# A change to a kernel

A Trainium2 kernel in raw Bass. Each change is traced through the code before it is run; then its result is given, and at the end why.

## The inputs

From the reference program:

~~~python
kernel_name = 'mk_recurrent_d2_jaxref_r8_5f2796'
~~~

The reference program's inputs, by name, type and shape:

~~~text
L0_attn_x: float32 [8, 512, 128]
L0_attn_down_w: float32 [128, 64]
L0_attn_down_b: float32 [64]
L0_attn_up_w: float32 [64, 128]
L0_attn_up_b: float32 [128]
L0_attn_norm1_w: float32 [64]
L0_attn_norm2_w: float32 [128]
L0_attn_qkv1_w: float32 [32, 96]
L0_attn_qkv1_b: float32 [96]
L0_attn_proj1_w: float32 [32, 32]
L0_attn_proj1_b: float32 [32]
L0_attn_rpb1: float32 [19, 8]
L0_attn_qkv2_w: float32 [32, 96]
L0_attn_qkv2_b: float32 [96]
L0_attn_proj2_w: float32 [32, 32]
L0_attn_proj2_b: float32 [32]
L0_attn_rpb2: float32 [39, 8]
L0_attn_ffn_w1: float32 [128, 256]
L0_attn_ffn_b1: float32 [256]
L0_attn_ffn_w2: float32 [256, 128]
L0_attn_ffn_b2: float32 [128]
L0_ffn_gate_w: float32 [8, 128]
L0_ffn_gate_b: float32 [8]
L0_ffn_w1: float32 [8, 256, 128]
L0_ffn_b1: float32 [8, 256]
L0_ffn_w3: float32 [8, 256, 128]
L0_ffn_b3: float32 [8, 256]
L0_ffn_w2: float32 [8, 128, 128]
L0_ffn_b2: float32 [8, 128]
L0_ffn_sw1: float32 [256, 128]
L0_ffn_sb1: float32 [256]
L0_ffn_sw3: float32 [256, 128]
L0_ffn_sb3: float32 [256]
L0_ffn_sw2: float32 [128, 128]
L0_ffn_sb2: float32 [128]
L1_attn_wq: float32 [128, 128]
L1_attn_wk: float32 [128, 128]
L1_attn_wv: float32 [128, 128]
L1_attn_wo: float32 [128, 128]
L1_attn_pope_bias: float32 [16, 8]
L1_ffn_ln_weight: float32 [128]
L1_ffn_router_w: float32 [128, 8]
L1_ffn_w1: float32 [8, 128, 352]
L1_ffn_w3: float32 [8, 128, 352]
L1_ffn_w2: float32 [8, 352, 128]
~~~

## The kernel

This version passes the check below. Parts that the changes do not touch are left out, as marked.

~~~python
from contextlib import ExitStack
import numpy as np
import concourse.bass as bass
from concourse import mybir
F32 = mybir.dt.float32
F32R = mybir.dt.float32r
I32 = mybir.dt.int32
ALU = mybir.AluOpType
ACT = mybir.ActivationFunctionType
AX = mybir.AxisListType
B, T, D = 8, 512, 128
NT = T // 128
TILES = B * NT
E = 8
WIN = (10, 20)
# ... lines 16 to 33 left out
BLK = 512
# ... lines 35 to 46 left out
MROW = 62
# ... lines 48 to 57 left out
def plan0(engine):
    out = []
    for s in range(B + 4):
        for what, b in (("stats", s), ("norm", s - 1), ("down", s - 2), ("raw", s - 3), ("squares", s - 3), ("xi", s - 4)):
            if 0 <= b < B:
                out.append((what, b))
    out.append(("ready",))
    period, step, start = (MOVED["plan"][w] for w in ("period", "step", "start"))
    moved, timed = MOVED.get(engine, {}), []
    def put(at, *items):
        for item in items:
            kind = item[0::2] if item[0] in ("window", "qk", "tail", "pair", "gate", "less", "even") else item[0]
            timed.append((at + moved.get(kind, 0), item))
# ... lines 71 to 81 left out
        for what, at in PIECE_AT.items():
# ... lines 83 to 90 left out
        at = start + step * k
# ... lines 92 to 100 left out
def plan1(engine):
# ... lines 102 to 105 left out
    def embed(at, b):
        for n, par in enumerate((2, 3, 0, 1)):
            put(at + n, ("qk", b, par), ("qkev", b, par))
        for n, which in enumerate((1, 0)):
            put(at + 4 + n, ("exp", b, which))
            put(at + 6 + n, ("ln", b, which))
        put(at + 8, ("mag", b))
        put(at + 10, ("hilo", b))
    for b in range(1, B):
        at = 1 if b == 1 else STEP1 * b - 1
# ... lines 116 to 120 left out
        put(at + 4, ("logits", b), ("logitsev", b), ("hout", b))
    for n in range(ROUTE_PARTS):
        put(ROUTE_AT + n, ("route", n))
    for n in range(2 * TILES):
        put(SEND_AT + n, ("send", n))
    embed(6, 1)
    put(5, ("v", 1), ("vev", 1))
    put(16, ("stack", 2))
    for b in range(2, B):
        embed(32 * b - 20, b)
        put(32 * b - 9, ("v", b), ("vev", b))
    for u in range(3, UNITS):
        put(16 * u - 9, ("stack", u))
    for u in range(UNITS):
        put(16 * u + 16, ("turn", u), ("minus", u))
        for g in range(2):
            at = LEAD + 16 * u + 9 + 8 * g
            put(at, ("oe", 2 * u + g))
            put(at + 1, ("oq", 2 * u + g), ("ot", 2 * u + g))
            if u % 2 and g:
                put(at + 3, ("out", u // 2), ("outev", u // 2))
                put(at + 5, ("wo", u // 2), ("woev", u // 2))
    for j in range(2):
        put(BLOCKS_AT - 9, ("up", j), ("w2", j))
    for j in range(2):
        put(BLOCKS_AT - 1, ("rows", j))
    for b in range(B - 1):
        at = max(BLOCKS_AT + 1 + 8 * b, LEAD + 32 * b + 41)
        put(at, ("get1", b))
        put(at + 5, ("sum1", b))
        put(at + 6, ("mix1", b))
# ... lines 152 to 158 stand in the diff
        n, items = f - LEAD, []
        if 2 * f < STEPS * UNITS:
            items += [("max", s // STEPS, s % STEPS) for s in (2 * f, 2 * f + 1)]
        if 0 <= n < 16 * UNITS:
            items.append(("scores", n // 16, n % 16))
        if n % 2 and 1 <= n // 2 <= 8 * UNITS:
            items.append(("pv", n // 2 - 1))
        for i, item in enumerate(items + slots[f]):
            kind = item[0] + "_first" if item[0] != "max" and f < BLOCKS_AT else item[0]
            timed.append((f + i / 64 + moved.get(kind, 0), item))
    timed += [(BLOCKS_AT - 0.005, item) for item in blocks_plan()]
    return out + [item for _, item in sorted(timed, key=lambda t: t[0])] + [("get1", B - 1), ("sum1", B - 1), ("mix1", B - 1)]
def blocks_plan():
    out = [("xs", 0), ("xrl", 0), ("rows", 2), ("xs", 1), ("xrl", 1), ("rows", 3)]
    for q in range(PARTS + 2):
        j, c = divmod(q, NCH)
        if q < PARTS:
            out += [("h1", q), ("h3", q), ("prod", q)]
            if c == NCH - 1 and j + 2 < NBLK:
                out.append(("up", j + 2))
        if q >= 2:
            out.append(("down", q - 2))
            if (q - 2) % NCH == NCH - 1:
                k = (q - 2) // NCH
                if k + 2 < NBLK:
                    out.append(("w2", k + 2))
                out.append(("yev", k))
                if k + 2 < NBLK:
                    out += [("xs", k + 2), ("xrl", k + 2)]
                if k + 4 < NBLK:
                    out.append(("rows", k + 4))
    return out
def turns0(plan):
    uses = []
    for what, *a in plan:
        if what == "norm":
            uses.append(("xnt", a[0]))
        elif (what, *a) == ("route", 4):
            uses.append(("prefix",))
        elif what == "sorted":
            uses.append(("xs", a[0]))
        elif what == "tail" and a[1] not in (2, 3):
            uses.append((("proj", "up", None, None, "h", "ffn1a", "ffn1b", "ffn2")[a[1]], a[0]))
    return {use: n for n, use in enumerate(uses)}
def turns1(plan):
    uses = []
    for what, *a in plan:
        if what == "norm":
            uses.append(("xnt", a[0]))
        elif (what, *a) == ("route", 4):
            uses.append(("prefix",))
        elif what == "out":
            uses.append(("ott", a[0]))
        elif what in ("logits", "qk", "v", "turn", "oq", "wo", "xs") and (what, a[0]) != ("qk", 0):
            uses.append((what, *a))
    return {use: n for n, use in enumerate(uses)}
SIGNALS = {
    "TensorE":
        "down gpair lpair y qkv S aux_full xit_tp "
        "qk_first one_full ms st pv hid1 hid3 y1",
    "ScalarE":
        "xi_sq qk_free init_a lexp qkv_sb wexp h3g h3l th sqs0 xit split_hi gth "
        "lexp1 xrh sexp soft ex oe th1 y1ev gth1 h hi_k0 hi mhi",
    "GpSimd":
        "prod rstd xi rstd0 x1_b split_lo pstep wsub weven wpv0 wpv1 rstd1 rat emb_k emb_q lo init_p",
    "VectorE":
        "init_v stats xn xi_raw prod_v wsub_v weven_v wpv0_v wpv1_v S_sb wmax0 wmax1 wsum wout0 wout1 "
        "lsub hot eb pos gw gused lused gg lc a yev x1 h0 s_done gsum x0 step "
        "rows01 stats1 xn1 lsub1 hot1 eb1 pos1 gw1 emb_q0 hi_q0 lo0 mx m2 fused ot gsum1 out emb_k0",
    "the last reader of a shared bank":
        "aux_free one_free",
# ... lines 230 to 236 stand in the diff
    with ctx:
        sem = {n: ctx.enter_context(nc.semaphore(n)) for n in " ".join(SIGNALS.values()).split()}
        def sb(name, shape, dt=F32, where=ctx):
            return where.enter_context(nc.sbuf_tensor(name, shape, dt))
        XS0D = nc.dram_tensor("XS0D", (SLOTS, D), F32, kind="Internal").ap()
        XS1D = nc.dram_tensor("XS1D", (SLOTS, D), F32, kind="Internal").ap()
        Y0D = nc.dram_tensor("Y0D", (SLOTS, D), F32, kind="Internal").ap()
        Y1D = nc.dram_tensor("Y1D", (SLOTS, D), F32, kind="Internal").ap()
        W1SD = nc.dram_tensor("W1SD", (E, 128, 4 * FF), F32, kind="Internal").ap()
        blocks = lambda d: d.rearrange("(j p t) d -> j p t d", p=128, t=NT)
        X = sb("X", [128, TILES, 128])
        XN = sb("XN", [128, TILES, 128])
        XNT = sb("XNT", [128, B, T])
        IDENT = sb("IDENT", [128, 128])
        ONES = sb("ONES", [128, 128])
        BELOW = sb("BELOW", [128, 128])
        COUNT = sb("COUNT", [128, E + NBLK])
        REV = sb("REV", [128, E])
        NHALF = sb("NHALF", [128, TILES])
        LNW = sb("LNW", [128, 1])
        ROUTW = sb("ROUTW", [128, E])
        WATT = sb("WATT", [128, 6, 128])
        TRIG = sb("TRIG", [128, 4, T])
        POPEB = sb("POPEB", [128, 2])
        PB = sb("PB", [128, 5, 2])
        STAT = sb("STAT", [128, 2, NT, 6])
        MV = sb("MV", [128, TILES, 2])
        VAR = sb("VAR", [128, TILES])
        SCALES = sb("SCALES", [128, 2, TILES])
# ... lines 266 to 329 left out
        QS = sb1("QS", [128, 3, 4, T], F32R)
        KS = sb1("KS", [128, 3, 4, T], F32R)
        V = sb1("V", [128, 2, NT, V_W])
        MAG = sb1("MAG", [128, 4, T])
        EH = sb1("EH", [128, 4, T])
# ... lines 335 to 338 left out
        OT = sb1("OT", [128, NT, 128])
# ... lines 340 to 342 left out
        YE1 = sb1("YE1", [128, 2, NT, 128])
        XS1 = sb1("XS1", [128, 2, NT, 128])
        W2 = sb1("W2", [128, 2, NCH, 128])
        with ExitStack() as early:
            YG = sb1("YG", [128, 2, 2, NT, 128], F32, early)
            X1N = sb1("X1N", [128, 2, NT, 128], F32, early)
            RT1 = sb1("RT1", [128, 10, TILES, E], F32, early)
            GS = sb1("GS", [128, T], F32, early)
        XRH = sb1("XRH", [128, 2, T], F32R)
        XRL = sb1("XRL", [128, 2, T], F32R)
        WH = sb1("WH", [128, 2, 4, FF], F32R)
        TH1 = sb1("TH1", [128, 2, T])
        SL = sb1("SL", [128, 2, T])
        YGF = A4[:, 0:2, :].rearrange("p k (t d) -> p k t d", t=NT)
        PS = ctx.enter_context(nc.psum_tensor("PS", [128, 8, 512], F32))
        first, second = plan0("PE"), plan1("PE")
        AUX, SHARED = turns0(first), turns1(second)
        begin = second.index(("h1", 0))
        end = second.index(("down", PARTS - 1))
        BEFORE = {w: sum(item[0] == w for item in second[:begin]) for w in ("max", "scores")}
        AFTER = {w: next(item for item in second[end:] if item[0] == w)[1:] for w in ("max", "scores")}
        ntok = lambda ap: ap.rearrange("p (t f) -> p t f", t=NT)
        tiles = lambda ap, b: ap[:, NT * b:NT * b + NT]
        shared = lambda b: XNT[:, b].rearrange("p (t d) -> p t d", t=NT)
        def bc(ap, shape, axis):
            return ap.unsqueeze(axis).to_broadcast(shape)
        def aux_filled(eng, *use):
            eng.wait_ge(sem["aux_full"], AUX[use] + 1)
            return PS[:, 7, :]
# ... lines 372 to 377 stand in the diff
            if b:
                eng.wait_ge(sem["hi"], 2 * b)
            else:
                eng.wait_ge(sem["hi_q0"], 1)
                eng.wait_ge(sem["hi_k0"], 1)
        def made(eng, what, b, each, done=None):
            n = (b if b < EARLY else b - EARLY) * each + (each if done is None else done)
            eng.wait_ge(sem[what + ("_v" if b < EARLY else "")], n)
        def window_rows(r, b):
            return (WD[:, b % 2, 0:2] if r else WD[:, b % 2, 2:3]).rearrange("p c (n k) -> p (c n) k", k=WIN[r])
        def products(eng, go, b, c):
            base = GROUPS * b
            if c == 0:
                eng.wait_ge(sem["qkv_sb"], 2 * b + 2)
            if base + c:
                eng.wait_ge(sem["S"], base + c)
            r = int(c < 2)
            q, kk = (QKV[r][:, b % 3, j, :].rearrange("p (w q) -> p w q", q=WIN[r]) for j in range(2))
            flat = G[:].rearrange("p s a -> p (s a)")
            for lo, hi in [(0, 7), (7, 13)] if c == 2 else [(w, w + 1) for w in range(4 * c, 4 + 3 * c)]:
                full = [128, hi - lo, WIN[r], WIN[r]]
                at = WIN[r] ** 2 * (lo - 4 * (c == 1))
                dst = flat[:, at:at + (hi - lo) * WIN[r] ** 2].rearrange("p (w q k) -> p w q k", q=WIN[r], k=WIN[r])
                ins = eng.tensor_tensor(dst, bc(q[:, lo:hi], full, 3), bc(kk[:, lo:hi], full, 2), ALU.mult)
            go("prod" + ("_v" if b < EARLY else ""), ins)
        def less_max(eng, go, r, b):
            eng.wait_ge(sem[f"wmax{r}"], b + 1)
            t = window_rows(r, b)
            go("wsub" + ("_v" if b < EARLY else ""),
# ... lines 407 to 428 left out
        def _(sp):
            x_t = A["x"].rearrange("(g p) d -> p g d", p=128)
            y_t = A["y"].rearrange("(b t p) d -> b p t d", b=B, t=NT)
            def load(dst, src, name):
                sp.dma_start(dst, src).then_inc(sem[name], 16)
# ... lines 434 to 459 left out
            for n, d in enumerate((XS0D, XS1D)):
# ... lines 461 to 470 left out
                for j, m in ((0, 8), (8, 8), (16, NBLK - 16)):
                    dst = d[BLK * j:BLK * (j + m)].rearrange("(p r c) d -> p r (c d)", p=128, c=4)
                    load(dst, bc(ZERO[:, 0:512], [128, m, 512], 1), f"zero{n}")
# ... lines 474 to 495 left out
            def spread(b):
                made(sp, "weven", b, 2)
                for r in (1, 0):
# ... lines 499 to 501 left out
                    for s in range(4):
# ... lines 503 to 506 left out
                        else:
                            n = TURN0 + (s == 3)
                            src = WD[rows, b % 2, 2, 0:n * WIN[0] ** 2]
                            dst = wide[:, TURN0 * s:TURN0 * s + n].rearrange("p w a -> p (w a)")
                            load(dst, bc(src, [32, 4, n * WIN[0] ** 2], 1), "wide0")
            for what, *a in plan0("SP"):
                if (what, *a[1:]) == ("pair", 0):
                    passing(a[0])
                elif (what, *a[1:]) == ("window", SPREAD_AT):
                    spread(a[0])
                elif what == "yev" and a[0] >= B:
                    j = a[0] - B
                    sp.wait_ge(sem["yev"], B + j + 1)
                    load(blocks(Y0D)[j], YE[:, j % 2], f"sto{j % 2}")
                elif what == "split":
                    split(*a)
            layer0_over(sp)
            def stack(u):
                b, half = divmod(u, 2)
                if u == 0:
                    sp.wait_ge(sem["rows01"], 2)
                if u >= 3:
                    sp.wait_ge(sem["pv"], 8 * (u - 2))
                for part, src in (("hi", EH), ("lo", MAG)):
                    lo_done(sp, b) if part == "lo" else hi_done(sp, b)
                    for dst, at, low in ((QS, 0, (0, 0, 1)), (KS, 2, (0, 1, 0))):
                        if u == 0 and dst is KS:
                            continue
                        for r in range(3):
# ... lines 536 to 543 stand in the diff
                    for par in range(2):
                        row = 64 * par + MROW + part
                        at = 32 * (u % 2) + 4 * par
                        load(QS[row:row + 1, u % 3].bitcast(F32), M2[at:at + 4, part, :], f"mst{u % 3}")
            def up_weights(j):
                if j == 0:
                    sp.wait_ge(sem["gw1"], 2)
                e = sp.value_load(EB[1][0:1, j:j + 1], min_val=0, max_val=E - 1)
                if j >= 2:
                    sp.wait_ge(sem["hid3"], NCH * (j - 1))
                load(WH[:, j % 2].rearrange("p s f -> p (s f)").bitcast(F32),
                     W1SD[bass.ds(e, 1)].rearrange("o p f -> p (o f)"), f"wh{j % 2}")
            def down_weights(j):
                e = sp.value_load(EB[1][0:1, j:j + 1], min_val=0, max_val=E - 1)
                if j >= 2:
                    sp.wait_ge(sem["y1"], NCH * (j - 1))
                load(W2[:, j % 2].rearrange("p c d -> p (c d)"),
                     A["w2"][bass.ds(e, 1)].rearrange("o p f -> p (o f)"), f"wd{j % 2}")
            def block_rows(j):
                if j == 0:
                    sp.wait_ge(sem["sent1"], 16 * 2 * TILES)
                if j >= 2:
                    sp.wait_ge(sem["one_full"], SHARED["xs", j - 2] + 1)
                load(XS1[:, j % 2], blocks(XS1D)[j], f"xs1_{j % 2}")
            for what, *a in plan1("SP"):
                if what == "stack":
                    stack(*a)
                elif what == "minus":
                    turn(*a)
# ... lines 573 to 582 left out
                elif what == "mix1":
                    sp.wait_ge(sem["out"], a[0] + 1)
                    load(y_t[a[0]], tiles(X, a[0]), "stored")
            sp.wait_ge(sem["stored"], 16 * B)
        @block.tensor
        def _(pe):
            def signal(ins, name):
                ins.then_inc(sem[name], 1)
            def aux(*use):
                if AUX[use]:
                    pe.wait_ge(sem["aux_free"], AUX[use])
                return PS[:, 7, :]
# ... lines 595 to 610 left out
            def down(b):
# ... lines 612 to 614 left out
                signal(tok_matmul(ntok(PS[:, 4 + b % 2, 0:NT * GD]), XNT[:, b], DOWN[:]), "down")
            def window(b, n):
                if n == 3:
# ... lines 618 to 620 left out
                    signal(turned(PS[0:64, 4, :], tiles(XIR, b)[:, :, 0:64]), "xit_tp")
                if n == 4:
                    pe.wait_ge(sem["xit"], b + 1)
                    for r in range(2):
                        for c in range(3):
                            for g in range(4):
                                a = SHIFT[r] + g * GRP[r]
                                ins = pe.matmul(PS[32 * g:32 * g + 32, 5 - r, c * GRP[r]:(c + 1) * GRP[r]],
# ... lines 629 to 631 left out
                if n - 1 in QK_AT:
# ... lines 633 to 639 left out
                    for s in range(4 - (c == 1)):
                        at = TURN0 * WIN[0] ** 2 * s if c == 2 else CELL * s
                        ins = pe.matmul(PS[32 * s:32 * s + 32, 4 + c % 2, 0:CELL], HEADSUM[:], flat[:, at:at + CELL],
# ... lines 643 to 678 left out
            def pair_up(k, pair):
# ... lines 680 to 686 left out
                for m in range(2):
                    at = 128 * (2 * pair + m)
                    ins = pe.matmul(PS[:, 2 * pair + m, :], w[:, at:at + 128], x, start=True, stop=True)
# ... lines 690 to 695 left out
            def expert_down(p):
# ... lines 697 to 702 left out
                for t in range(NT):
                    out = PS[:, 6, 128 * t:128 * t + 128]
# ... lines 705 to 723 left out
                elif what == "tail":
                    tail(*a)
                elif what == "sorted":
                    sorted_rows(*a)
                elif what == "pair":
                    pair_up(*a)
                elif what == "down_e":
                    expert_down(*a)
            layer0_over(pe)
            def bank(*use):
                n = SHARED[use]
                if n:
                    pe.wait_ge(sem["one_free"], n)
                return PS[:, 7, :], "one_full"
            def norm1(b):
                out, full = bank("xnt", b)
                pe.wait_ge(sem["xn1"], b + 1)
                signal(turned(out, X1N[:, b % 2]), full)
            def logits1(b):
                out, full = bank("logits", b)
                signal(tok_matmul(out[:, 0:NT * E].rearrange("p (t e) -> p t e", e=E), XNT[:, b], ROUTW[:]), full)
            def qk(b, n):
                out, full = bank("qk", b, n) if b else (PS[:, n, :], "qk_first")
                if b == 0:
                    pe.wait_ge(sem["one_free"], SHARED["xnt", 0] + 1)
                signal(pe.matmul(out, WATT[:, n, :], XNT[:, b], start=True, stop=True), full)
            def values(b):
                out, full = bank("v", b)
                signal(tok_matmul(ntok(out), XNT[:, b], WATT[:, 4, :]), full)
# ... lines 753 to 760 stand in the diff
                signal(pe.matmul(PS[:, s % 4, :], QS[rows, u % 3, hp, 128 * t:128 * t + 128], KS[rows, u % 3, hp, :],
                                 start=True, stop=True), "ms")
            def turn(u):
                out, full = bank("turn", u)
                pe.wait_ge(sem["mx"], STEPS // 2 * (u + 1))
                for t in range(NT):
                    ins = pe.transpose(out[0:8, 128 * t:128 * t + 128], MX[:, u % 2, t, :], IDENT[:])
                signal(ins, full)
            def attend(m):
                u, n = divmod(m, 8)
                g, k = divmod(n, NT)
                pe.wait_ge(sem["ex"], 2 * m + 2)
                if n == 0:
                    pe.wait_ge(sem["one_free"], SHARED["v", u // 2] + 1)
                if k == 0 and m:
                    pe.wait_ge(sem["oe"], 2 * u + g)
                for a in range(4):
                    at = (8 * (u % 2) + 4 * g + a) * (HD1 + 1)
                    ins = pe.matmul(PS[32 * a:32 * a + 32, 6, :], V[:, u // 2 % 2, k, at:at + 32], P[:, m % 2, a, :],
                                    start=k == 0, stop=k == NT - 1)
                signal(ins, "pv")
            def scores(u, i):
                n, half = divmod(i, 2)
                g, k = divmod(n, NT)
                m = 8 * u + n
                if i == 0:
                    pe.wait_ge(sem[f"mst{u % 3}"], 16 * 4 * (u // 3 + 1))
                if (u, i) == tuple(AFTER["scores"]):
                    pe.wait_ge(sem["y1ev"], NBLK)
                for a in range(2 * half, 2 * half + 2):
# ... lines 791 to 795 left out
                    signal(pe.matmul(PS[:, 4 + s % 2, :], KS[rows, u % 3, hp, 128 * k:128 * k + 128], QS[rows, u % 3, hp, :],
# ... lines 797 to 803 left out
            def hidden(which, q):
                j, c = divmod(q, NCH)
                f, m = FCH[c]
                if which == 0:
                    if q < 2:
                        pe.wait_ge(sem["mx"], BEFORE["max"] // 2)
                    else:
                        pe.wait_ge(sem["fused"], q - 1)
# ... lines 812 to 814 left out
                out = PS[0:m, 2 * (q % 2) + which, :]
                for n, (w, x) in enumerate(((which, XRH), (which, XRL), (2 + which, XRH))):
                    ins = pe.matmul(out, WH[:, j % 2, w, f:f + m], x[:, j % 2, :], start=n == 0, stop=n == 2)
                signal(ins, ("hid1", "hid3")[which])
# ... lines 819 to 822 left out
            def down1(q):
                j, c = divmod(q, NCH)
                m = FCH[c][1]
                pe.wait_ge(sem["fused"], q + 1)
# ... lines 827 to 832 left out
                for t in range(NT):
                    ins = pe.matmul(PS[:, 4 + j % 2, 128 * t:128 * t + 128], A4[0:m, q % 3, 128 * t:128 * t + 128],
# ... lines 835 to 837 left out
            for what, *a in plan1("PE"):
# ... lines 839 to 842 left out
                elif (what, *a) == ("route", 4):
                    out, full = bank("prefix")
                    pe.wait_ge(sem["hot1"], 1)
# ... lines 846 to 860 left out
                elif what == "out":
                    out, full = bank("ott", a[0])
                    pe.wait_ge(sem["ot"], 4 * a[0] + 4)
# ... lines 864 to 877 left out
        def _(act):
            def go(name, *a, **k):
                act.activation(*a, **k).then_inc(sem[name], 1)
            def norm(b):
                go("aux_free", XNT[:, b], aux_filled(act, "xnt", b), ACT.Copy)
            def window(b, n):
                if n == 3:
                    act.wait_ge(sem["xit_tp"], b + 1)
                    act.activation(XIT[:, 0:T], PS[0:64, 4, :], ACT.Copy, scale=N1W[:, 0:1])
                    go("xit", XIT[:, PADT:PADT + SHIFT[1]], PS[0:64, 4, 0:SHIFT[1]], ACT.Copy, scale=N1W[:, 0:1])
                if n == 4:
# ... lines 889 to 891 left out
                    for r in range(2):
                        act.wait_ge(sem["qkv"], 2 * b + r + 1)
                        for c in range(3):
                            ins = act.activation(QKV[r][:, b % 3, c, :], PS[:, 5 - r, c * GRP[r]:(c + 1) * GRP[r]],
# ... lines 896 to 914 left out
            def gate(k, s):
# ... lines 916 to 919 left out
                go(("h3g", "h3l")[s], H3[:, s, :], PS[:, 2 * s + 1, :], ACT.Identity, bias=bias[:, 2 * s + 1:2 * s + 2])
# ... lines 921 to 936 left out
                    act.wait_ge(sem["init_v"], 3)
                elif what == "squares":
                    b = a[0]
                    act.wait_ge(sem["xi_raw"], b + 1)
                    if b >= 2:
                        act.wait_ge(sem["xi_sq"], b - 1)
                    for t in range(NT):
                        g = NT * b + t
                        ins = act.activation(GL[:, b % 2, 64 * t:64 * t + 64], XIR[:, g, 0:64], ACT.Square, accum_out=SQX[:, g:g + 1])
                    ins.then_inc(sem["xi_sq"], 1)
                elif what == "trig":
                    act.wait_ge(sem["init_v"], 7)
                    go("init_a", PB[:, 3], PB[:, 1], ACT.Sin)
                    go("init_a", PB[:, 4], PB[:, 2], ACT.Sin)
                elif (what, *a) == ("route", 1):
                    act.wait_ge(sem["lsub"], 1)
                    go("lexp", RT0[:, 1], RT0[:, 0], ACT.Exp)
                elif what == "window":
                    window(*a)
                elif what == "tail":
                    tail(*a)
                elif what == "sorted":
                    go("aux_free", XST[:, a[0] % 2, :], aux_filled(act, "xs", a[0]), ACT.Copy)
                elif what == "gate":
                    gate(*a)
                elif what == "silu":
                    silu(*a)
                elif what == "split":
                    split(*a)
# ... lines 966 to 979 stand in the diff
                if step == "exp":
                    for n in (2 * which, 2 * which + 1):
                        if b:
                            act.wait_ge(sem["one_free"], SHARED["qk", b, n] + 1)
                        else:
# ... lines 985 to 991 stand in the diff
            def values(b):
                src, free = bank_filled(act, "v", b)
                if b == 0:
                    act.wait_ge(sem["init_p"], 6)
                if b >= 2:
                    act.wait_ge(sem["pv"], 16 * (b - 1))
                heads = V[:, b % 2, :, 0:H1 * (HD1 + 1)].rearrange("p t (h d) -> p t h d", h=H1)
                act.activation(heads[:, :, :, 0:HD1], src.rearrange("p (t h d) -> p t h d", t=NT, h=H1),
                               ACT.Copy).then_inc(free, 1)
            def scores(u, i):
                n, half = divmod(i, 2)
                m = 8 * u + n
                act.wait_ge(sem["st"], 4 * m + 2 * half + 2)
                if m >= 2:
                    act.wait_ge(sem["pv"], m - 1)
                go("ex", P[:, m % 2, 2 * half:2 * half + 2, :], PS[:, 4:6, :], ACT.Exp, scale=HD1 ** -0.5)
            def gate(q):
                m = FCH[q % NCH][1]
                act.wait_ge(sem["hid1"], q + 1)
                if q >= 2:
                    act.wait_ge(sem["fused"], q - 1)
                go("th1", TH1[0:m, q % 2, :], PS[0:m, 2 * (q % 2), :], ACT.Tanh, scale=0.5)
            def sorted_rows(j):
                src, _ = bank_filled(act, "xs", j)
                if j >= 2:
                    act.wait_ge(sem["hid3"], NCH * (j - 1))
                go("xrh", XRH[:, j % 2, :], src, ACT.Copy, scale=LNW[:, 0:1])
            def block_out(j):
                act.wait_ge(sem["y1"], NCH * (j + 1))
                if j >= 2:
                    act.wait_ge(sem[f"sto1_{j % 2}"], 16 * (j // 2))
# ... lines 1023 to 1036 stand in the diff
                    go("hi_k0", EH[:, 2:4].bitcast(F32R), MAG[:, 2:4], ACT.Copy)
                elif what == "hilo":
                    b = a[0]
                    for which in (1, 0):
                        act.wait_ge(sem[("emb_q", "emb_k")[which]], b)
                        at = slice(2 * which, 2 * which + 2)
                        go("hi", EH[:, at].bitcast(F32R), MAG[:, at], ACT.Copy)
                elif (what, *a) == ("stack", 0):
                    first_keys()
                elif what == "hout":
                    b = a[0]
                    act.wait_ge(sem["xn1"], b + 1)
                    act.wait_ge(sem["rat"], b + 1)
                    act.wait_ge(sem["x0"], b + 1)
                    for t in range(NT):
                        g = NT * b + t
                        ins = act.activation(XN[:, g, :], X1N[:, b % 2, t, :], ACT.Copy, scale=RAT[:, g:g + 1])
                    ins.then_inc(sem["h"], 1)
                elif what == "sum":
                    b = a[0]
                    act.wait_ge(sem["gsum"], b + 1)
                    if b:
                        act.wait_ge(sem["x0"], b)
                    go("gth", GS[:], XNT[:, b], ACT.Silu)
                    if b == 0:
                        act.preload_act_table_set("natural_log_exp_and_others")
                elif what == "normev":
                    src, free = bank_filled(act, "xnt", a[0])
                    act.activation(XNT[:, a[0]], src, ACT.Copy).then_inc(free, 1)
                elif (what, *a) == ("route", 1):
                    act.wait_ge(sem["lsub1"], 1)
                    go("lexp1", RT1[:, 1], RT1[:, 0], ACT.Exp)
                elif what == "qkev":
# ... lines 1070 to 1078 left out
                elif what in ("exp", "ln"):
# ... lines 1080 to 1082 left out
                elif what == "oe":
# ... lines 1084 to 1087 left out
                    go("oe", OE[:, grp % 2, :], PS[:, 6, :], ACT.Copy)
# ... lines 1089 to 1100 left out
                elif what == "sum1":
                    b = a[0]
                    act.wait_ge(sem["gsum1"], b + 1)
# ... lines 1104 to 1107 left out
        def _(pool):
            done = {}
            def go(name, ins):
                done[name] = done.get(name, 0) + 1
                ins.then_inc(sem[name], 1)
                pool.wait_ge(sem[name], done[name])
            def rsqrt(dst, src, scale, eps, name):
                n = src.shape[1]
                go("pstep", pool.tensor_scalar(VAR[:, 0:n], src, scale, eps, ALU.mult, ALU.add))
                go(name, pool.tensor_tensor(dst, VAR[:, 0:n], NHALF[:, 0:n], ALU.pow))
# ... lines 1118 to 1169 left out
            def scales(b):
                pool.wait_ge(sem["stats1"], b + 1)
# ... lines 1172 to 1180 left out
            def gather(b, src, pos, dst, name):
                for k in range(2):
                    for t in range(NT):
                        g = NT * b + t
                        pool.indirect_dma_start(dst[:, k, t, :], None, src,
                                                bass.IndirectOffsetOnAxis(pos[:, k, g:g + 1], 0)).then_inc(sem[name], 16)
            for what, *a in plan1("POOL"):
# ... lines 1188 to 1196 left out
                elif what == "send":
                    n = a[0]
                    g, k = divmod(n, 2)
                    if n == 0:
                        pool.wait_ge(sem["pos1"], 2)
                    pool.wait_ge(sem["mx"], SEND_AT + n - 2)
                    pool.indirect_dma_start(XS1D, bass.IndirectOffsetOnAxis(POS[1][:, k, g:g + 1], 0), XN[:, g, :],
                                            None).then_inc(sem["sent1"], 16)
                elif what == "mag":
# ... lines 1206 to 1208 left out
                    for which in (1, 0):
                        pool.wait_ge(sem["soft"], 2 * b + 2 - which)
                        mag, rel = MAG[:, 2 * which:2 * which + 2], EH[:, 2 * which:2 * which + 2]
                        trig = TRIG[:, 2:4] if which else bc(TRIG[:, 0], [128, 2, T], 1)
                        go("pstep", pool.tensor_tensor(mag, mag, rel, ALU.add))
                        go(("emb_q", "emb_k")[which], pool.tensor_tensor(mag, mag, trig, ALU.mult))
                elif what == "hilo" and a[0]:
                    b = a[0]
                    pool.wait_ge(sem["hi"], 2 * b)
                    go("lo", pool.tensor_tensor(MAG[:], MAG[:], EH[:], ALU.subtract))
                elif what == "get1":
# ... lines 1220 to 1224 left out
                    if b >= 1:
                        pool.wait_ge(sem["gsum1"], b)
                    gather(b, Y1D, POS[1], YGF, "ygf")
        @block.vector
        def _(dve):
            count = [0]
            def go(name, ins):
                ins.then_inc(sem[name], 1)
            def step(ins):
                count[0] += 1
                ins.then_inc(sem["step"], 1)
                dve.wait_ge(sem["step"], count[0])
# ... lines 1237 to 1249 left out
            def normalise(b, dst, scale, name):
                for t in range(NT):
                    ins = dve.tensor_scalar(dst[:, t, :], X[:, NT * b + t, :], MV[:, NT * b + t, 0:1], scale[:, t:t + 1],
# ... lines 1253 to 1328 left out
            def combine(b, yg, gw, dst, first_adds, name):
                for k in range(2):
                    for t in range(NT):
                        g = NT * b + t
                        w = gw[:, k, g:g + 1]
                        if k == 0 and not first_adds:
                            ins = dve.tensor_scalar(dst[:, t], yg[:, k, t], w, None, ALU.mult)
                        else:
                            ins = dve.scalar_tensor_tensor(dst[:, t], yg[:, k, t], w, dst[:, t], ALU.mult, ALU.add)
# ... lines 1338 to 1358 left out
            def window(b, n):
                if n - 2 in QK_AT:
                    c = QK_AT[n - 2]
                    dve.wait_ge(sem["S"], GROUPS * b + c + 1)
# ... lines 1363 to 1368 left out
                    go("S_sb", dve.tensor_tensor(WD[0:rows, b % 2, c], PS[0:rows, 4 + c % 2, 0:CELL],
# ... lines 1370 to 1398 left out
            def gate(k, s):
# ... lines 1400 to 1404 left out
                go(("gused", "lused")[s], dve.scalar_tensor_tensor(UL[:, k % 2, s, :], PS[:, 2 * s, :],
# ... lines 1406 to 1421 left out
            def expert_out(p):
                dve.wait_ge(sem["y"], p + 1)
                y = ntok(PS[:, 6, :])
# ... lines 1425 to 1433 left out
            def trig():
# ... lines 1435 to 1444 left out
                for par in range(2):
                    init(dve.tensor_scalar(TRIG[:, 2 + par, :], TRIG[:, 0, :], PB[:, 1, par:par + 1], None, ALU.mult))
                    init(dve.scalar_tensor_tensor(TRIG[:, 2 + par, :], TRIG[:, 1, :], PB[:, 2, par:par + 1],
                                                  TRIG[:, 2 + par, :], ALU.mult, ALU.add))
            init(dve.memset(ONES[:], 1.0))
            for what, *a in plan0("DVE"):
# ... lines 1451 to 1457 left out
                elif what == "raw":
# ... lines 1459 to 1462 left out
                    go("xi_raw", dve.tensor_tensor(tiles(XIR, b), ntok(PS[:, 4 + b % 2, 0:NT * GD]),
# ... lines 1464 to 1494 left out
            go("rows01", dve.memset(KS[:].bitcast(F32), 1.0))
            go("rows01", dve.memset(QS[:].bitcast(F32), 0.0))
            def embed():
                dve.wait_ge(sem["soft"], 1)
                step(dve.tensor_tensor(MAG[:, 2:4], MAG[:, 2:4], EH[:, 2:4], ALU.add))
                go("emb_k0", dve.tensor_tensor(MAG[:, 2:4], MAG[:, 2:4], TRIG[:, 2:4], ALU.mult))
                dve.wait_ge(sem["soft"], 2)
                mag, rel = MAG[:, 0:2], EH[:, 0:2]
                step(dve.tensor_tensor(mag, mag, rel, ALU.add))
                go("emb_q0", dve.tensor_tensor(mag, mag, bc(TRIG[:, 0], [128, 2, T], 1), ALU.mult))
            def prod(q):
# ... lines 1506 to 1508 left out
                step(dve.scalar_tensor_tensor(u, TH1[0:m, q % 2, :], 1.0, PS[0:m, 2 * (q % 2), :], ALU.add, ALU.mult))
# ... lines 1510 to 1512 left out
                go("fused", dve.tensor_tensor(A4[0:m, q % 3, :], u, PS[0:m, 2 * (q % 2) + 1, :], ALU.mult))
# ... lines 1514 to 1521 left out
                    step(dve.tensor_tensor(g, ntok(th), s, ALU.mult))
                else:
                    step(dve.scalar_tensor_tensor(g, ntok(th), 1.0, g, ALU.add, ALU.mult))
                    step(dve.scalar_tensor_tensor(g, g, 0.5, s, ALU.mult, ALU.mult))
                go("x0" if done == "gth" else "out", dve.tensor_tensor(tiles(X, b), tiles(X, b), g, ALU.add))
            for what, *a in plan1("DVE"):
                if what == "sum":
                    b = a[0]
                    dve.wait_ge(sem[f"yg{b % 2}"], 16 * 8 * (b // 2 + 1))
                    combine(b, YG[:, b % 2], GW[0], shared(b), True, "gsum")
                elif what == "mix":
                    mix(a[0], shared(a[0]), GS[:], tiles(XN, a[0]), "gth")
                elif what == "stats":
                    dve.wait_ge(sem["x0"], a[0] + 1)
                    statistics(a[0], "stats1")
                elif what == "norm":
                    b = a[0]
                    dve.wait_ge(sem["rstd1"], b + 1)
                    if b >= 2:
                        dve.wait_ge(sem["one_full"], SHARED["xnt", b - 2] + 1)
                        dve.wait_ge(sem["h"], b - 1)
                    normalise(b, X1N[:, b % 2], SCALES[:, 0, NT * b:NT * b + NT], "xn1")
                elif what == "logitsev":
                    src, free = bank_filled(dve, "logits", a[0])
                    n = SHARED["logits", a[0]] + 1
                    dve.tensor_copy(tiles(RT1[:, 9], a[0]), src[:, 0:NT * E].rearrange("p (t e) -> p t e", e=E)).then_inc(free, 1)
                    dve.wait_ge(free, n)
                elif what == "route":
                    if a[0] == 0:
                        dve.wait_ge(sem["h"], B)
# ... lines 1552 to 1557 stand in the diff
                    b = a[0]
                    if b == 0:
                        dve.wait_ge(sem["emb_q0"], 1)
                        go("hi_q0", dve.tensor_copy(EH[:, 0:2].bitcast(F32R), MAG[:, 0:2]))
                        dve.wait_ge(sem["hi_k0"], 1)
                        go("lo0", dve.tensor_tensor(MAG[:, 2:4], MAG[:, 2:4], EH[:, 2:4], ALU.subtract))
                        dve.wait_ge(sem["hi_q0"], 1)
                        go("lo0", dve.tensor_tensor(MAG[:, 0:2], MAG[:, 0:2], EH[:, 0:2], ALU.subtract))
                elif what == "max":
                    u, i = a
                    s = STEPS * u + i
                    hp, t, par = i // 8, i // 2 % 4, i % 2
                    if i == 0 and u >= 2:
                        dve.wait_ge(sem["one_full"], SHARED["turn", u - 2] + 1)
                    if par:
                        dve.wait_ge(sem["ms"], s + 1)
                        go("mx", dve.tensor_reduce(MX[:, u % 2, t].rearrange("p (o h) -> p o h", o=2)[:, :, hp],
                                                   PS[:, s % 4 - 1:s % 4 + 1, :], AX.X, ALU.max))
                elif what == "minus":
                    u = a[0]
                    src, free = bank_filled(dve, "turn", u)
                    dve.wait_ge(sem["mhi"], u + 1)
                    m2 = M2[32 * (u % 2):32 * (u % 2) + 8]
                    dve.scalar_tensor_tensor(m2[:, 1, :].bitcast(F32R), src[0:8], -1.0, m2[:, 0, :],
                                             ALU.mult, ALU.subtract).then_inc(free, 1)
                    dve.wait_ge(free, SHARED["turn", u] + 1)
                    dve.sem_inc(sem["m2"], 1)
                elif what == "ot":
                    grp = a[0]
                    src, free = bank_filled(dve, "oq", grp)
# ... lines 1588 to 1592 left out
                    dst = OT[:].rearrange("p t (h d) -> p t h d", h=H1)[:, :, 4 * (grp % 4):4 * (grp % 4) + 4]
                    dve.tensor_tensor(dst, o[:, :, :, 0:HD1], bc(den, [128, NT, 4, HD1], 3), ALU.mult).then_inc(free, 1)
                    dve.wait_ge(free, SHARED["oq", grp] + 1)
                    dve.sem_inc(sem["ot"], 1)
# ... lines 1597 to 1600 left out
                elif what == "sum1":
# ... lines 1602 to 1606 left out
                    combine(b, YGF, GW[1], ntok(A4[:, 2, :]), False, "gsum1")
                elif what == "mix1":
                    mix(a[0], ntok(A4[:, 2, :]), TH1[:, 0, :], shared(a[0]), "gth1")
def kernel(**inputs):
# ... lines 1611 to 1614 left out
    def expert(w1, w3, b1, b3, w2):
        w = np.stack([w1[::2], w3[::2], w1[1::2], w3[1::2]]).transpose(2, 0, 1).reshape(128, 512)
        b = np.stack([b1[::2], b3[::2], b1[1::2], b3[1::2]], 1)
        return np.concatenate([w, b, w2.T], 1)
    wb = np.stack([expert(*(g[f"L0_ffn_{n}"][e] for n in ("w1", "w3", "b1", "b3", "w2"))) for e in range(E)])
# ... lines 1620 to 1623 left out
    heads = np.array([[(2 * (4 * half + j) + par) * HD1 + d
                       for half in range(2) for c in range(2) for d in range(HD1) for j in range(4)] for par in range(2)])
    watt = np.stack([g[f"L1_attn_{n}"].T[:, heads[par]] for n in ("wq", "wk") for par in range(2)]
# ... lines 1627 to 1631 left out
    trig = np.stack([np.concatenate([cos, sin] * 2), np.concatenate([-sin, cos] * 2)], 1).astype(np.float32)
# ... lines 1633 to 1638 left out
    qkvb = np.tile(np.stack([g[f"L0_attn_qkv{r + 1}_b"].reshape(3, 32).T for r in range(2)], 1), (4, 1, 1))
    mask = [np.zeros((128, n), np.float32) for n in (4 * WIN[0] ** 2, CELL)]
    for r, (row, at) in enumerate(((120, 3 * WIN[0] ** 2), (24, 0))):
# ... lines 1642 to 1644 left out
        mask[r][row:row + 8, at:at + w * w] = last.reshape(-1)
# ... lines 1646 to 1680 left out
~~~

## The check

Each version is built for the chip and then run in the instruction-level simulator with its race detector on. The run must end, and the outputs must be finite and agree with the reference within bounds. A version can fail by a data race, a semaphore race, a deadlock, NaN or inf, wrong values, a read of memory that it has not written, or a refusal by the build. The simulator fills memory that was never written with NaN and refuses most reads of bytes that still belong to an earlier tile.

## Change 1, to the kernel above

~~~diff
--- before.py
+++ after.py
@@ -152,7 +152,7 @@
     out = [("get", 0), ("sum", 0), ("mix", 0), ("stats", 0), ("get", 1), ("norm", 0), ("normev", 0)]
     for n in (2, 3, 0, 1):
         out += [("qk", 0, n), ("qkev", 0, n)]
-    out += [("exp", 0, 1), ("exp", 0, 0), ("ln", 0, 1), ("ln", 0, 0), ("mag", 0), ("hilo", 0), ("stack", 0), ("hout", 0),
+    out += [("exp", 0, 1), ("ln", 0, 1), ("exp", 0, 0), ("ln", 0, 0), ("mag", 0), ("hilo", 0), ("stack", 0), ("hout", 0),
             ("v", 0), ("vev", 0), ("logits", 0), ("logitsev", 0), ("stack", 1)]
     moved, timed = MOVED1.get(engine, {}), []
     for f in range(count):
@@ -230,7 +230,7 @@
     "DMA":
         "x_in0 x_in1 x_in2 x_in3 w_a w_b w_c zero0 zero1 sent wb0 wb1 wb2 wb3 xs0 xs1 sto0 sto1 yg0 yg1 "
         "wide0 wide1 staged split_out sent1 wh0 wh1 wd0 wd1 xs1_0 xs1_1 sto1_0 sto1_1 ygf "
-        "stk0 stk1 stk2 mst0 mst1 mst2 stored",
+        "stk_a stk0 stk1 stk2 mst0 mst1 mst2 stored",
 }
 def build(nc, A):
     ctx = ExitStack()
@@ -372,6 +372,8 @@
         def bank_filled(eng, *use):
             eng.wait_ge(sem["one_full"], SHARED[use] + 1)
             return PS[:, 7, :], sem["one_free"]
+        def pair_rows(src, at, j):
+            return src[j:64:4, at, :]
         def lo_done(eng, b):
             eng.wait_ge(*((sem["lo"], b) if b else (sem["lo0"], 2)))
         def hi_done(eng, b):
@@ -536,8 +538,15 @@
                             for par in range(2):
                                 row = 64 * par + 16 * r
                                 if low[r] == (part == "lo"):
-                                    load(dst[row:row + 16, u % 3].bitcast(F32), src[64 * half:64 * half + 64, at + par, :],
-                                         f"stk{u % 3}")
+                                    if u == 0:
+                                        load(dst[row:row + 16, 0, 0].bitcast(F32), pair_rows(src, at + par, 0), "stk_a")
+                                    else:
+                                        load(dst[row:row + 16, u % 3].bitcast(F32), src[64 * half:64 * half + 64, at + par, :],
+                                             f"stk{u % 3}")
+                if u == 0:
+                    for src, row, par in [(EH, 0, 0), (EH, 0, 1), (EH, 16, 0), (EH, 16, 1), (MAG, 32, 0), (MAG, 32, 1)]:
+                        for j in range(1, 4):
+                            load(QS[64 * par + row:64 * par + row + 16, 0, j].bitcast(F32), pair_rows(src, par, j), "stk0")
             def turn(u):
                 for part in range(2):
                     sp.wait_ge(sem[("mhi", "m2")[part]], u + 1)
@@ -753,8 +762,10 @@
             def row_max(u, i):
                 s = STEPS * u + i
                 hp, t, par = i // 8, i // 2 % 4, i % 2
-                if i == 0:
-                    pe.wait_ge(sem[f"stk{u % 3}"], 16 * 12 * (u // 3 + 1))
+                if u == 0 and i == 0:
+                    pe.wait_ge(sem["stk_a"], 16 * 12)
+                if i == (0 if u else 8):
+                    pe.wait_ge(sem[f"stk{u % 3}"], 16 * (12 * (u // 3 + 1) + 24 * (u % 3 == 0)))
                 if s >= 4 and par == 0:
                     pe.wait_ge(sem["mx"], s // 2 - 1)
                 rows = slice(64 * par, 64 * par + MROW)
@@ -966,14 +977,17 @@
             layer0_over(act)
             def relu_abs(b, n):
                 if n == 2 and b:
+                    if b == 1:
+                        act.wait_ge(sem["stk_a"], 16 * 12)
                     for u in (2 * b - 2, 2 * b - 1):
-                        act.wait_ge(sem[f"stk{u % 3}"], 16 * 12 * (u // 3 + 1))
+                        act.wait_ge(sem[f"stk{u % 3}"], 16 * (12 * (u // 3 + 1) + 24 * (u % 3 == 0)))
                 if b:
                     src, free = bank_filled(act, "qk", b, n)
                 else:
                     act.wait_ge(sem["qk_first"], (n + 2) % 4 + 1)
                     src, free = PS[:, n, :], sem["qk_free"]
-                act.activation(EH[:, n, :], src, ACT.Relu)
+                if b:
+                    act.activation(EH[:, n, :], src, ACT.Relu)
                 act.activation(MAG[:, n, :], src, ACT.Abs).then_inc(free, 1)
             def softplus(b, which, step):
                 at = slice(2 * which, 2 * which + 2)
@@ -985,7 +999,7 @@
                             act.wait_ge(sem["qk_free"], (n + 2) % 4 + 1)
                     go("sexp", MAG[:, at], MAG[:, at], ACT.Exp, scale=-1.0)
                 else:
-                    if which:
+                    if which and b:
                         act.preload_act_table_set("natural_log_exp_and_others")
                     act.wait_ge(sem["sexp"], 2 * b + 2 - which)
                     go("soft", MAG[:, at], MAG[:, at], ACT.Ln, bias=1.0)
@@ -1023,14 +1037,19 @@
                 go("y1ev", YE1[:, j % 2].rearrange("p t d -> p (t d)"), PS[:, 4 + j % 2, :], ACT.Copy, scale=0.5)
             def first_keys():
                 act.wait_ge(sem["rows01"], 2)
+                placed = []
                 for part, src in (("hi", EH), ("lo", MAG)):
                     act.wait_ge(sem["lo0" if part == "lo" else "hi_k0"], 1)
                     for r in range(3):
                         if (r == 1) == (part == "lo"):
                             for par in range(2):
                                 row = 64 * par + 16 * r
-                                act.dma_start(KS[row:row + 16, 0].bitcast(F32),
-                                              src[0:64, 2 + par, :]).then_inc(sem["stk0"], 16)
+                                act.dma_start(KS[row:row + 16, 0, 0].bitcast(F32),
+                                              pair_rows(src, 2 + par, 0)).then_inc(sem["stk_a"], 16)
+                                placed.append((src, row, 2 + par))
+                for src, row, at in placed:
+                    for j in range(1, 4):
+                        act.dma_start(KS[row:row + 16, 0, j].bitcast(F32), pair_rows(src, at, j)).then_inc(sem["stk0"], 16)
             for what, *a in plan1("ACT"):
                 if (what, *a) == ("hilo", 0):
                     act.wait_ge(sem["emb_k0"], 1)
@@ -1552,6 +1571,10 @@
                         dve.wait_ge(sem["one_free"], 1 + max(SHARED["logits", b] for b in range(B)))
                         dve.wait_ge(sem["rat"], B)
                     route(1, RT1, 1.0, *a)
+                elif what == "qkev" and a[0] == 0:
+                    n = a[1]
+                    dve.wait_ge(sem["qk_first"], (n + 2) % 4 + 1)
+                    step(dve.tensor_scalar(EH[:, n, :], PS[:, n, :], 0.0, None, ALU.max))
                 elif what == "mag" and a[0] == 0:
                     embed()
                 elif what == "hilo":
~~~

### Trace

1. The diff, hunk by hunk.
- Hunk 1: the plan for b = 0 becomes exp(0,1), ln(0,1), exp(0,0), ln(0,0); touches MAG, `sexp`, `soft`.
- Hunk 2: new DMA semaphore `stk_a`.
- Hunk 3: `pair_rows` gives `src[j:64:4, at, :]`, 16 partitions at step 4.
- Hunk 4: SP's stack(0) loads `QS[.., 0, 0]` on `stk_a`, then j = 1..3 on `stk0`.
- Hunk 5: PE's `row_max` waits on `stk_a` at (0,0), on `stk0` at i = 8 for u = 0, with +24 when u % 3 == 0.
- Hunk 6: ACT's `relu_abs` gets the same counts and drops the Relu into EH for b = 0.
- Hunk 7: the table preload in ln is skipped for b = 0.
- Hunk 8: `first_keys` splits the KS loads as in hunk 4.
- Hunk 9: DVE gains `qkev` for b = 0, reading `PS[:, n, :]` and writing `EH[:, n, :]`.

2. Hunk 9 against hunk 6: are the two readers of bank n kept apart? PE writes the bank by `out, full = ... (PS[:, n, :], "qk_first")`, in the order n = 2, 3, 0, 1, so `qk_first` reaches 1, 2, 3, 4. The formula (n + 2) % 4 + 1 gives 1, 2, 3, 4 for those n, which agrees.
ACT runs `act.wait_ge(sem["qk_first"], (n + 2) % 4 + 1)` and then `act.activation(MAG[:, n, :], src, ACT.Abs).then_inc(free, 1)` with src = `PS[:, n, :]`.
DVE runs `dve.wait_ge(sem["qk_first"], (n + 2) % 4 + 1)` and then `tensor_scalar(EH[:, n, :], PS[:, n, :], 0.0, None, ALU.max)`.
For n = 2 both are released by the single increment that takes `qk_first` to 1, and both read all 128 partitions and 512 columns of bank 2.

3. Neighbours on each engine, for an order by another path. On DVE the items before qkev(0,2) are `norm` 0 and earlier, and `normev` is an ACT item. The new branch has one wait, on `qk_first`, and none on `qk_free`. Its completion goes to `step`, and the only printed wait on `step` is DVE's own `dve.wait_ge(sem["step"], count[0])`.
On ACT, `relu_abs(0, n)` is printed whole. With b = 0 it skips the `stk` waits and holds only the `qk_first` wait. ACT's earlier `normev` 0 waits on `one_full`, a PE signal, and ends before the qk matmul, which waits on `one_free`. It therefore cannot carry any knowledge of DVE's later read.
The same holds for n = 3, 0, 1. ACT's first wait on anything DVE does after these reads is `emb_k0` at hilo 0, after all four Abs. DVE's first wait on ACT afterwards is `soft` ≥ 1 in `embed`, after all four max operations. No edge exists in either direction.

4. Does read against read count? The Trainium skill, PSUM — Partial Sum Buffer, states that two different engines on one bank × quadrant at once raise `PSUM_COLLISION`, a ScalarE read with a VectorE read included, and that colliding readers get wrong data. Before the change both reads of bank n were ACT's own. Now banks 2, 3, 0 and 1 each have an unordered ACT read and DVE read on all four quadrants. This is a PSUM bank conflict, and it is present on every schedule.

5. Later reuse of banks 0 to 3. `row_max` writes `PS[:, s % 4, :]`, first after `stk_a` ≥ 192. Those loads follow `hi_q0`, `hi_k0` and `lo0`, which DVE reaches after its stepped qkev reads, and which depend through `soft` on ACT's Abs. The overwrite is ordered after both readers.

6. EH written by DVE. `embed` reads `EH[:, 2:4]` and `EH[:, 0:2]` on DVE, after each write was waited for by `step`. ACT's `hi_k0` copy into `EH[:, 2:4]` follows `act.wait_ge(sem["emb_k0"], 1)`. The operand is legal: one PSUM input, an fp32 SBUF output. Whether an earlier user of EH's bytes needs a wait that only ACT held is in lines left out.

7. Counts on `stk_a`. SP, u = 0, QS only, low = (0,0,1): hi gives r = 0, 1 × 2 par = 4 loads, lo gives r = 2 × 2 = 2, total 6. ACT: hi gives r = 0, 2 × 2 = 4, lo gives r = 1 × 2 = 2, total 6. The sum is 12 loads, 192, matching `16 * 12` on PE and ACT. It is the full count, so one set of increments meets it.

8. Counts on `stk0`. For u = 0 SP adds 6 × 3 = 18 and ACT 6 × 3 = 18, so 36, and the wait is 16 × (12 + 24) = 576. For u = 3: 36 + 12 = 48 = 12 × 2 + 24. For u = 6: 60 = 36 + 24. For u = 1, 2, 4 the term is zero and the counts 12, 12, 24 stand. Can stack(3) mix into the wait for 576? It starts with `sp.wait_ge(sem["pv"], 8 * (u - 2))`, behind PE's wait at (0,8), and its hi part needs `hi` ≥ 2, behind ACT's wait at relu_abs(1,2). Both waits see exactly 36 loads.

9. `row_max` for u = 0. i = 0..7 has hp = 0 and reads `QS[rows, 0, 0, ...]` and `KS[rows, 0, 0, :]`, covered by `stk_a`. i = 8 has hp = 1 and waits for `stk0` = 576 first. Rows 48 to 61 come from the `rows01` memsets, which SP and ACT wait for. The SP list (EH,0), (EH,16), (MAG,32) matches low = (0,0,1). The loads behind `stk0` wait on nothing PE does later, so no cycle forms.

10. Layout. The old copy took 64 partitions × T into 16 rows × 4 × T, so source partition 4·row + j lands at (row, j). `src[j:64:4]` selects exactly those 16 partitions. The step of 4 sits in dim 0; the Trainium skill, DMA: Bandwidth & Descriptors, warns only about partition steps in non-leading dims. Whether the builder accepts the stepped slice the Trainium skill does not say, so a small chance of refusal remains.

11. Hunk 1, semaphore values. exp(0,1) makes `sexp` 1; ln(0,1) waits 2·0 + 2 − 1 = 1 and makes `soft` 1; exp(0,0) makes `sexp` 2; ln(0,0) waits 2 and makes `soft` 2. exp waits on `qk_free` 1, 2 for which = 1 and 3, 4 for which = 0. DVE's adds on `MAG[:, 2:4]` run beside ACT's work on `MAG[:, 0:2]`, disjoint bytes. This order is sound.

12. Hunk 7. The same set is still preloaded at `sum` with b == 0, before these activations, and by the Trainium skill, ScalarE: Activation LUTs, that set holds both exp and ln. The removed call carried no semaphore wait.

13. Weighing. The counts, the layout and the reorder all close. One fault stays open: ScalarE's Abs and VectorE's max read `PS[:, 2, :]`, then banks 3, 0 and 1, released by the same `qk_first` value with nothing between them. It is certain on every schedule and is met at the start of the second plan. A refusal of the stepped partition slice would come earlier but no printed line supports it. The forecast is a data race by PSUM bank conflict.

Verdict before the run: it fails with a data race (chance of passing: 17 in 100).

### Result

The version failed with a data race.

~~~text
PsumBankConflict: PSUM bank conflict (core 0): Activation READ(PS) and the earlier DVE READ(PS) both use PSUM bank 2, partitions 0-31, and nothing orders them: the earlier instruction is DVE instruction #534 and engine Activation is only synchronized with DVE instructions through #533.
Prior Instruction I-12367 : DVE TensorScalarPtr wait:S[qk_first]>=1 out=[dt.float32@EH_set+1024:[[2048, 128], [1, 512]]] in=[dt.float32@PS_set+1024:[[4096, 128], [1, 512]], 0] op0=AluOpType.max reverse0=False op1=AluOpType.bypass reverse1=False apply_transpose=False is_tensor_scalar_addr=False is_scalar_tensor_tensor=False is_tensor_tensor_scan=False negate_second_output=False  update:S[step]++1
Current Instruction I-7819 : ACT Activation wait:S[qk_first]>=1 out=[dt.float32@MAG_set+1024:[[2048, 128], [1, 512]]] in=[dt.float32@PS_set+1024:[[4096, 128], [1, 512]], 0, 1, 0] func=ActivationFunctionType.Abs  update:S[qk_free]++1
~~~

## Trying a fix

Step 3 already found it: DVE instruction #534, the max on PSUM bank 2, and ACT's Abs both wait only for `qk_first` >= 1; ACT knows DVE through #533. The DVE read can be made to follow Abs: it then waits on `qk_free` at the same count, for all four banks.

~~~diff
--- before.py
+++ after.py
@@ -1574,5 +1574,5 @@
                 elif what == "qkev" and a[0] == 0:
                     n = a[1]
-                    dve.wait_ge(sem["qk_first"], (n + 2) % 4 + 1)
+                    dve.wait_ge(sem["qk_free"], (n + 2) % 4 + 1)
                     step(dve.tensor_scalar(EH[:, n, :], PS[:, n, :], 0.0, None, ALU.max))
                 elif what == "mag" and a[0] == 0:
~~~

Abs raises `qk_free` to 1, 2, 3, 4 for n = 2, 3, 0, 1, so each max follows Abs on its bank and, through it, the matmul. ACT reaches no wait on later DVE work before the four Abs, so no cycle forms. Later increments come from ACT in order. Bank reuse still follows both reads. The remaining risk is a fault hidden behind this one, in the split loads or EH's earlier use. Chance of passing: 85 in 100.

The patched version passed the check.

The run confirms that holding DVE's max behind `qk_free` clears the conflict and that the split loads and EH's new writer pass with it; the patched version was not run on a chip. The patch cures the fault. It gives up only the simultaneous read of one bank: VectorE may still read a bank while ScalarE reads the next. "ACT reaches no wait on later DVE work" rests partly on the left-out lines of ACT's `qkev` branch.

## Why change 1 failed

The rule comes from the Trainium skill, PSUM — Partial Sum Buffer: two engines must not use one bank × quadrant at once, reads against reads included. In the kernel before the change both reads were ACT's own, so its queue kept them apart. A chip would be harmed when the reads overlap: a collision error and wrong read data (not run on a chip).

The trace in hindsight. The forecast was right, and steps 2 to 4 decided it. The counts recompute: 12 loads and 192 on `stk_a`; 36 loads and 576 on `stk0`, then 48 and 60 loads. Step 6 left earlier users of EH to left-out lines, step 10 left the stepped partition slice open, and step 12 assumed that no left-out line changes the table set. The build accepted the slice, and the patched version keeps all three and clears the simulator; on the chip they are not run.

To carry over. When one of two reads of a PSUM bank is moved to another engine, check that a semaphore orders the two readers against each other; both waiting on the matmul's signal orders them only against the writer, and reads by two engines that overlap in time in one bank × quadrant collide.
